# Prologue of the MoE-then-GRU kernel: split GRU weight loads, moved transpose rounds, and the scan started one schedule slot later

A Trainium2 kernel in raw Bass, reviewed for correctness before it was run.

## The reference

~~~python
import numpy as np
import jax
import jax.numpy as jnp
def _softmax(x, axis=-1):
    return jax.nn.softmax(x, axis=axis)
def _gelu(x):
    return jax.nn.gelu(x, approximate=True)
def _silu(x):
    return jax.nn.silu(x)
def _sigmoid(x):
    return jax.nn.sigmoid(x)
def _layernorm(x, axis=-1, eps=1e-05):
    m = jnp.mean(x, axis=axis, keepdims=True)
    v = jnp.var(x, axis=axis, keepdims=True)
    return (x - m) / jnp.sqrt(v + eps)
def _scatter_add(tgt, idx, src, axis=0):
    return tgt.at[idx].add(src)
def _segment_sum(src, seg, n):
    return jax.ops.segment_sum(src, seg, n)
kernel_name = 'mk_cond_resid_d2_seqx_r4_f08289'
def setup_inputs(seed: int=0):
    np.random.seed(seed)
    _w = jnp.asarray
    def _rec_inputs():
        import jax
        import jax.numpy as jnp
        _rk = jax.random.key(seed)
        x = -0.0002928 + 1 * jax.random.normal(jax.random.fold_in(_rk, 1), (8, 512, 256), jnp.float32)
        _lenS = 512 - jax.random.randint(jax.random.fold_in(_rk, 7), (8,), 0, max(1, 512 // 4) + 1, jnp.int32)
        _lenS2 = 512 - jax.random.randint(jax.random.fold_in(_rk, 8), (8,), 0, max(1, 512 // 4) + 1, jnp.int32)
        cond_1024 = 0.0061147 + 1.02565 * jax.random.normal(jax.random.fold_in(_rk, 11), (8, 256), jnp.float32)
        return (x, cond_1024)
    x, cond_1024 = _rec_inputs()
    def _L0_cond_setup():
        import jax, jax.numpy as jnp
        import numpy as np
        D, HS, HE, E, K = (256, 512, 256, 8, 2)
        B, T = (4, 256)
        N_SHARED = 1
        key = jax.random.key(seed)
        ks = jax.random.split(key, 9)
        g = lambda k, shape, s: jax.random.normal(k, shape, jnp.float32) * s
        return {'x': g(ks[0], (B, T, D), 1.0), 't_emb': g(ks[1], (B, D), 1.0), 'router_W': g(ks[2], (2 * D, E), 0.01), 'router_bias': jnp.zeros((E,), jnp.float32), 'w1': g(ks[3], (D, HS), 0.02), 'w3': g(ks[4], (D, HS), 0.02), 'w2': g(ks[5], (HS, D), 0.02), 'W1e': g(ks[6], (E, D, HE), 0.02), 'W2e': g(ks[7], (E, HE, D), 0.02)}
    _L0_cond_all = _L0_cond_setup()
    _L0_cond_in = {k: v for k, v in _L0_cond_all.items() if k in ('router_W', 'router_bias', 'w1', 'w3', 'w2', 'W1e', 'W2e')}
    del _L0_cond_all
    def _L1_cond_setup():
        import jax, jax.numpy as jnp
        import numpy as np
        B, T, C = (64, 128, 256)
        key = jax.random.key(seed)
        ks = jax.random.split(key, 17)
        s_in = 1.0 / np.sqrt(C)
        def lin(kw, kb, fan_in):
            s = 1.0 / np.sqrt(fan_in)
            W = jax.random.uniform(kw, (C, fan_in), jnp.float32, -s, s)
            b = jax.random.uniform(kb, (C,), jnp.float32, -s, s)
            return (W, b)
        Wxz, bxz = lin(ks[0], ks[1], C)
        Whz, bhz = lin(ks[2], ks[3], C)
        Wxr, bxr = lin(ks[4], ks[5], C)
        Whr, bhr = lin(ks[6], ks[7], C)
        Wxh, bxh = lin(ks[8], ks[9], C)
        Whh, bhh = lin(ks[10], ks[11], C)
        Whq, bhq = lin(ks[12], ks[13], C)
        X = jax.random.normal(ks[14], (B, T, C), jnp.float32)
        h0 = jax.random.normal(ks[15], (B, C), jnp.float32)
        return {'X': X, 'h0': h0, 'Wxz': Wxz, 'bxz': bxz, 'Whz': Whz, 'bhz': bhz, 'Wxr': Wxr, 'bxr': bxr, 'Whr': Whr, 'bhr': bhr, 'Wxh': Wxh, 'bxh': bxh, 'Whh': Whh, 'bhh': bhh, 'Whq': Whq, 'bhq': bhq}
    _L1_cond_all = _L1_cond_setup()
    _L1_cond_in = {k: v for k, v in _L1_cond_all.items() if k in ('Wxz', 'bxz', 'Whz', 'bhz', 'Wxr', 'bxr', 'Whr', 'bhr', 'Wxh', 'bxh', 'Whh', 'bhh', 'Whq', 'bhq')}
    del _L1_cond_all
    return {'x': x, 'cond_1024': cond_1024, 'L0_cond_router_W': _L0_cond_in['router_W'], 'L0_cond_router_bias': _L0_cond_in['router_bias'], 'L0_cond_w1': _L0_cond_in['w1'], 'L0_cond_w3': _L0_cond_in['w3'], 'L0_cond_w2': _L0_cond_in['w2'], 'L0_cond_W1e': _L0_cond_in['W1e'], 'L0_cond_W2e': _L0_cond_in['W2e'], 'L1_cond_Wxz': _L1_cond_in['Wxz'], 'L1_cond_bxz': _L1_cond_in['bxz'], 'L1_cond_Whz': _L1_cond_in['Whz'], 'L1_cond_bhz': _L1_cond_in['bhz'], 'L1_cond_Wxr': _L1_cond_in['Wxr'], 'L1_cond_bxr': _L1_cond_in['bxr'], 'L1_cond_Whr': _L1_cond_in['Whr'], 'L1_cond_bhr': _L1_cond_in['bhr'], 'L1_cond_Wxh': _L1_cond_in['Wxh'], 'L1_cond_bxh': _L1_cond_in['bxh'], 'L1_cond_Whh': _L1_cond_in['Whh'], 'L1_cond_bhh': _L1_cond_in['bhh'], 'L1_cond_Whq': _L1_cond_in['Whq'], 'L1_cond_bhq': _L1_cond_in['bhq']}
def reference(x, cond_1024, L0_cond_router_W, L0_cond_router_bias, L0_cond_w1, L0_cond_w3, L0_cond_w2, L0_cond_W1e, L0_cond_W2e, L1_cond_Wxz, L1_cond_bxz, L1_cond_Whz, L1_cond_bhz, L1_cond_Wxr, L1_cond_bxr, L1_cond_Whr, L1_cond_bhr, L1_cond_Wxh, L1_cond_bxh, L1_cond_Whh, L1_cond_bhh, L1_cond_Whq, L1_cond_bhq):
    import jax
    import jax.numpy as jnp
    def _L0_cond_ref(x, t_emb, router_W, router_bias, w1, w3, w2, W1e, W2e):
        import jax, jax.numpy as jnp
        import numpy as np
        D, HS, HE, E, K = (256, 512, 256, 8, 2)
        B, T = (4, 256)
        N_SHARED = 1
        Bb, Tt, C = x.shape
        xf = x.reshape(-1, C)
        tf = jnp.broadcast_to(t_emb[:, None, :], (Bb, Tt, C)).reshape(-1, C)
        N = xf.shape[0]
        shared = jax.nn.silu(xf @ w1) * (xf @ w3) @ w2
        s = jax.nn.sigmoid((jnp.concatenate([xf, tf], axis=-1) @ router_W).astype(jnp.float32))
        sel_scores = s + router_bias
        _, topk_idx = jax.lax.top_k(sel_scores, K)
        s_sel = jnp.take_along_axis(s, topk_idx, axis=1)
        denom = s_sel.sum(axis=1, keepdims=True)
        gates = jnp.where(denom > 1e-09, s_sel / (denom + 1e-09), 1.0 / K).astype(x.dtype)
        combine = jnp.zeros((N, E), x.dtype).at[jnp.arange(N)[:, None], topk_idx].add(gates)
        h = jax.nn.gelu(jnp.einsum('nc,ech->enh', xf, W1e), approximate=False)
        y = jnp.einsum('enh,ehc->enc', h, W2e)
        routed = jnp.einsum('ne,enc->nc', combine, y)
        return ((shared + routed) / (N_SHARED + K)).reshape(Bb, Tt, C)
    def _L1_cond_ref(X, h0, Wxz, bxz, Whz, bhz, Wxr, bxr, Whr, bhr, Wxh, bxh, Whh, bhh, Whq, bhq):
        import jax, jax.numpy as jnp
        import numpy as np
        B, T, C = (64, 128, 256)
        Xz = jnp.einsum('btc,hc->tbh', X, Wxz) + bxz
        Xr = jnp.einsum('btc,hc->tbh', X, Wxr) + bxr
        Xh = jnp.einsum('btc,hc->tbh', X, Wxh) + bxh
        def step(H, xs):
            xz, xr, xh = xs
            Z = jax.nn.sigmoid(xz + H @ Whz.T + bhz)
            R = jax.nn.sigmoid(xr + H @ Whr.T + bhr)
            H_tilda = jnp.tanh(xh + R * H @ Whh.T + bhh)
            H_new = Z * H + (1.0 - Z) * H_tilda
            Y = H_new @ Whq.T + bhq
            return (H_new, Y)
        _, Ys = jax.lax.scan(step, h0, (Xz, Xr, Xh))
        return jnp.transpose(Ys, (1, 0, 2))
    x = x + _L0_cond_ref(x, cond_1024, L0_cond_router_W, L0_cond_router_bias, L0_cond_w1, L0_cond_w3, L0_cond_w2, L0_cond_W1e, L0_cond_W2e)
    x = x + _L1_cond_ref(x, cond_1024, L1_cond_Wxz, L1_cond_bxz, L1_cond_Whz, L1_cond_bhz, L1_cond_Wxr, L1_cond_bxr, L1_cond_Whr, L1_cond_bhr, L1_cond_Wxh, L1_cond_bxh, L1_cond_Whh, L1_cond_bhh, L1_cond_Whq, L1_cond_bhq)
    return x
_drawn_inputs = setup_inputs
def setup_inputs(seed=0):
    import zlib
    import numpy as np
    out = dict(_drawn_inputs(seed))
    spreads = {'L0_cond_router_bias': (0.0, 0.554)}
    factors = {'cond_1024': 2.983,
     'L0_cond_router_W': 8.0,
     'L0_cond_w1': 7.149,
     'L0_cond_w3': 7.03,
     'L0_cond_w2': 7.05,
     'L0_cond_W1e': 4.449,
     'L0_cond_W2e': 4.341,
     'L1_cond_bxz': 47.982,
     'L1_cond_Whz': 4.074,
     'L1_cond_bhz': 52.178,
     'L1_cond_Wxr': 40.356,
     'L1_cond_bxr': 64.0,
     'L1_cond_Whr': 64.0,
     'L1_cond_bhr': 64.0,
     'L1_cond_bxh': 20.631,
     'L1_cond_bhh': 21.956,
     'L1_cond_Whh': 3.397,
     'L1_cond_bhq': 5.762}
    for name, (base, spread) in spreads.items():
        noise = np.random.default_rng([zlib.crc32(name.encode()), seed]).standard_normal(out[name].shape)
        drawn = base * np.exp(spread * noise) if base else spread * noise
        out[name] = jnp.asarray(drawn.astype(out[name].dtype))
    for name, factor in factors.items():
        out[name] = (out[name] * factor).astype(out[name].dtype)
    return out
~~~

## The kernel before

This version passed the check below.

Parts that the change does not touch are left out, as marked.

~~~python
import concourse.bass as bass
from concourse import mybir
from contextlib import ExitStack
def moe_then_gru(nc, x, cond, router_w, router_b, w1, w3, w2, we1, we2,
                 wxz, bxz, whz, bhz, wxr, bxr, whr, bhr, wxh, bxh, whh, bhh, whq, bhq, out):
    F32 = mybir.dt.float32
    F32R = mybir.dt.float32r
    ALU = mybir.AluOpType
    ACT = mybir.ActivationFunctionType
    AX = mybir.AxisListType
    B, T, C = x.shape
    P = 128
    TS = P // B
    NT = T // TS
    KC = C // P
    HS = w1.shape[1]
    NE = we1.shape[0]
    HE = we1.shape[2]
    NSH = HS // P
    NUP = NSH + NE
    NDN = 1 + NE
    NG = 4
    GW = C // NG
    Q = 32
    NI = GW // Q
    GATES = 3
    RW = GATES * GW
    PAIR = 2 * P
    XRING = NT // 2
    FEW = 2
    TOP_K = 2
    SHARE = 1.0 / (1 + TOP_K)
    HALF = TS // 2
    ctx = ExitStack()
    with ctx:
        def sb(name, shape, dtype=F32):
            return ctx.enter_context(nc.sbuf_tensor(name, shape, dtype))
        def sem(name):
            return ctx.enter_context(nc.semaphore(name))
# ... lines 40 to 48 left out
        w3_high = sb("w3_high", [P, KC, HS], F32R)
        w2_sb = sb("w2_sb", [P, NSH, C])
        we1_low = sb("we1_low", [P, NE, KC, HE], F32R)
        we1_high = sb("we1_high", [P, NE, KC, HE], F32R)
        gru_raw = sb("gru_raw", [P, 11, KC, C])
        raw = [gru_raw[:, r, :, :] for r in range(7)]
        ordered = {r: gru_raw[:, 7 + i, :, :] for i, r in enumerate((1, 3, 5, 6))}
        we2_sb = sb("we2_sb", [P, NE, HE // P, C])
        wxT = sb("wxT", [P, KC, NG, RW])
        whT = sb("whT", [P, GATES, NI, C])
        wqT = sb("wqT", [P, NI, C])
        bias_rows = sb("bias_rows", [P, NG, RW])
        bias_q = sb("bias_q", [P, C])
        ident = sb("ident", [P, P])
# ... lines 63 to 75 left out
        okay = sb("okay", [P, NT])
        hid = sb("hid", [P, NSH, PAIR])
        x_high = sb("x_high", [P, 2, 2, KC, P], F32R)
        x_low = sb("x_low", [P, 2, 2, KC, P], F32R)
# ... lines 80 to 82 left out
        hid_e = late_x.rearrange("p (e k t) -> p e k t", e=NE, k=HE // P)
        first_sig = x_all[:, NT // 2 - 4:NT // 2, :].rearrange("p n c -> p (n c)").rearrange("p (u t) -> p u t", u=NSH)
        late_xT = xT_all[:, NT // 2:, :, :].rearrange("p n k t -> p (n k t)")
        x_blocks = xT_all[:, 8:10, :, :]
        w1_raw, w3_raw = (late_xT[:, KC * HS * (2 + i):KC * HS * (3 + i)].rearrange("p (k h) -> p k h", k=KC) for i in range(2))
        bias_h = late_xT[:, 0:NG * RW].rearrange("p (j c) -> p j c", j=NG)
        spent = gru_raw[:, :, :, :].rearrange("p r o c -> p (r o c)")
        xs = spent[:, 0:TS * RW].rearrange("p (t c) -> p t c", t=TS)
        spent = spent[:, TS * RW:]
        later_sig = spent[:, 0:NSH * PAIR].rearrange("p (u t) -> p u t", u=NSH)
        spent = spent[:, NSH * PAIR:]
        xproj = spent[:, 0:NG * RW].rearrange("p (j c) -> p j c", j=NG)
        y_out = spent[:, NG * RW + C:NG * RW + 2 * C]
        yst = spent[:, NG * RW + 2 * C:NG * RW + 3 * C].rearrange("p (i t) -> p i t", i=NI)
        yst_by_sequence = yst.rearrange("p i (b t) -> p i b t", b=B)
        h0_rows = sb("h0_rows", [P, NI, Q])
        t_r = sb("t_r", [P, NI, Q])
        t_z = sb("t_z", [P, NI, Q])
        a_row = sb("a_row", [P, NI, Q])
        t_h = sb("t_h", [P, NI, Q])
        t_rT = sb("t_rT", [P, NI, Q])
        rhT = sb("rhT", [P, NI, B])
        h0T = sb("h0T", [P, NI, Q])
        factors = sb("factors", [P, NI, Q, 2])
        terms = sb("terms", [P, NI, Q, 2])
        hist = sb("hist", [P, TS, NI, B, 2])
        r_bank = ctx.enter_context(nc.psum_tensor("r_bank", [P, 512], F32))
        zc_bank = ctx.enter_context(nc.psum_tensor("zc_bank", [P, 512], F32))
        up_ps = [ctx.enter_context(nc.psum_tensor(f"up_ps{i}", [P, 512], F32)) for i in range(2)]
        dn_ps = [ctx.enter_context(nc.psum_tensor(f"dn_ps{i}", [P, 512], F32)) for i in range(2)]
        misc = ctx.enter_context(nc.psum_tensor("misc", [P, 512], F32))
        aux = ctx.enter_context(nc.psum_tensor("aux", [P, 512], F32))
        r_ps, z_ps, c_ps = r_bank[:, 0:GW], zc_bank[:, 0:GW], zc_bank[:, GW:2 * GW]
        tr_ps = [r_bank, zc_bank]
        by_group = nc.dram_tensor("gate_inputs_by_group", [NG, P, RW], F32, kind="Internal").ap()
        ld_x = [sem(f"ld_x{i}") for i in range(2)]
        ld_router = sem("ld_router")
        ld_h0 = sem("ld_h0")
        ld_gru = sem("ld_gru")
        ld_bias = sem("ld_bias")
        ld_w13 = [sem(f"ld_w13_{i}") for i in range(2)]
        ld_w2 = sem("ld_w2")
        ld_we1 = [sem(f"ld_we1_{i}") for i in range(NE // FEW)]
        ld_we2 = [sem(f"ld_we2_{i}") for i in range(NE // FEW)]
        ident0 = sem("ident0")
        ident_ready = sem("ident_ready")
        consts_ready = sem("consts_ready")
        ordered_done = sem("ordered_done")
        tr_done = sem("tr_done")
        tr_act = sem("tr_act")
        tr_dve = sem("tr_dve")
        ld_late = [sem(f"ld_late{i}") for i in range(2)]
        late_xT_ready = sem("late_xT_ready")
        logits_done = sem("logits_done")
        logits_ready = sem("logits_ready")
        warmed = sem("warmed")
        score_ready = sem("score_ready")
        gates_ready = sem("gates_ready")
        dve_setup = sem("dve_setup")
        bias_ready = sem("bias_ready")
        up_done = sem("up_done")
        sig_done = sem("sig_done")
        silu_done = sem("silu_done")
        shared_ready = sem("shared_ready")
# ... lines 147 to 153 left out
        xp_stored = [sem(f"xp_stored{q}") for q in range(2)]
        xs_first = sem("xs_first")
        xs_second = sem("xs_second")
        bits_set = sem("bits_set")
# ... lines 158 to 164 left out
        x_high_ready = sem("x_high_ready")
        x_split = sem("x_split")
        hT_ready = sem("hT_ready")
        r_done = sem("r_done")
        z_done = sem("z_done")
        c_done = sem("c_done")
        tr_ready = sem("tr_ready")
        tz_ready = sem("tz_ready")
        th_ready = sem("th_ready")
        trT_done = sem("trT_done")
        a_ready = sem("a_ready")
        aT_done = sem("aT_done")
        thT_done = sem("thT_done")
        rhT_ready = sem("rhT_ready")
        yst_ready = sem("yst_ready")
        y_done = sem("y_done")
        kept_busy = sem("kept_busy")
        x1_biased = sem("x1_biased")
        last_kept = sem("last_kept")
        y_ready = sem("y_ready")
        out_stored = sem("out_stored")
        EARLY = 4
        WEIGHTS = [(0, "x", 0), (2, "x", 1), (4, "x", 2), (1, "h", 0), (3, "h", 1), (5, "h", 2), (6, "q", 0)]
        WSCALE = {"x": [1.0, 1.0, 1.0], "h": [1.0, 1.0, 0.5], "q": [1.0]}
        HEAD_TR = [("x", 0), ("x", 1), ("cond", 0)]
        ROUND_TR = [[], [], [("w", 0), ("w", 1)], [("w", 2), ("w", 3)], [("w", 4), ("w", 5)], [("w", 6)], [], []]
        GROUPS = HEAD_TR + sum(ROUND_TR, [])
        NTR = len(GROUPS)
        WEIGHTS_DONE = GROUPS.index(("w", len(WEIGHTS) - 1)) + 1
        gru_w = [wxr, whr, wxz, whz, wxh, whh, whq]
        gate_bx = [bxr, bxz, bxh]
        gate_bh = [bhr, bhz, bhh]
        LDR, LDG = 16 * 3, 16 * 7
        LDB = 16 * (2 * GATES + 1)
        COLS = [slice(i * GW, (i + 1) * GW) for i in range(GATES)]
        def in_round(e):
            sizes = [len(HEAD_TR)] + [len(r) for r in ROUND_TR]
            return range(sum(sizes[:e + 1]), sum(sizes[:e + 2]))
        def evacuate(m):
            kind, i = GROUPS[m]
            src = tr_ps[m % 2]
            if kind == "x":
                return xT_all[:, 2 * i:2 * i + 2, :, :].rearrange("p n k t -> p (n k t)"), src[:, 0:512], 1.0
            if kind == "cond":
                return condT[:, :, :].rearrange("p k t -> p (k t)"), src[:, 0:C], 1.0
            _, part, gate = WEIGHTS[i]
            s = WSCALE[part][gate]
            if part == "x":
                return wxT[:, :, :, COLS[gate]], src[:, 0:KC * C].rearrange("p (k j n) -> p k j n", k=KC, j=NG), s
            if part == "h":
                return whT[:, gate, :, :].rearrange("p k c -> p (k c)"), src[:, 0:KC * C], s
            return wqT[:, :, :].rearrange("p k c -> p (k c)"), src[:, 0:KC * C], s
        def sig(p):
            return first_sig if p == 0 else later_sig
        UNITS = [~0, ~1, ~2, ~3] + list(range(NE))
        NGR = 1 + NE
        UP_MM = 2 * KC * 3
        SPAN = 2 * TS
        FIRST_STEP = 7
        FIRST_R = SPAN - FIRST_STEP - TS
        NPAIR = NT // 2
        PIECES = 2
        PCOLS = GATES * C // PIECES
        PROJ1 = {2: (-2, 0, 0), 3: (-2, 0, 1), 4: (-2, 1, 0), 5: (-2, 1, 1), 18: (-1, 0, 0), 19: (-1, 0, 1), 20: (-1, 1, 0), 21: (-1, 1, 1)}
        X1_2 = {1: -2, 17: -1}
        OUT2 = {2: -4, 18: -3}
        LAST_DOWN2 = {0: -2, 16: -1}
        UP_ORDER = [SPAN - 1] + [r for r in range(SPAN - 1) if r not in OUT2 and r not in LAST_DOWN2]
        SIX_UPS = (4, 12, 14, 20, 22, 24, 26, 28)
        UP_GAP2, begin = {}, 0
        for r in UP_ORDER:
            end = begin + (3 if r in X1_2 else 6 if r in SIX_UPS else 5)
            UP_GAP2[r] = range(begin, end)
            begin = end
        assert begin == len(UNITS) * UP_MM
        def chunks_of(g):
            return NSH if g == 0 else HE // P
        def in_slots(kind, i, tile, count):
            return [(kind, i, tile, part, 0, 2) for part in range(count)]
        FIRST_HALVES = [(0, k, h) for k in range(chunks_of(0)) for h in range(2)]
        NEXT_HALVES = [(g, k, h) for g in range(1, NGR - 1) for k in range(chunks_of(g)) for h in range(2)]
        DOWNS1 = {r: [] for r in range(SPAN)}
        GAP2 = {r: [] for r in range(SPAN)}
        def place_downs(r, tile, halves):
# ... lines 249 to 264 left out
        UP_ACT2 = {3: 0, 6: 1, 8: 2, 10: 3, 13: 4, 15: 5, 20: 6, 22: 7, 24: 8, 26: 9, 28: 10, 31: 11}
        SILU1 = {4: 0, 7: 1, 9: 2, 11: 3}
        HIDDEN1 = {5: 0, 8: 1, 10: 2, 12: 3}
        BIAS2 = {3: (0, -2), 5: (1, -2), 19: (0, -1), 21: (1, -1)}
        FINISH2 = {2: -4, 18: -3}
# ... lines 270 to 276 left out
        LATE_LOADS = NG * 2 * KC + 1
# ... lines 278 to 281 left out
            return xT_all[:, at:at + 2, :, :].rearrange("p n k t -> p (n k t)")
        def x_of(t):
            return x_all[:, t % XRING, :]
        def turn(t, g):
            return NGR * t + g
        def down_bank(g):
            return dn_ps[0] if g % 2 == 1 or g == NE else dn_ps[1]
        def place_of(n, s):
            sp = s + TS * ((n + 1) % 2)
            return (n + 1) // 2 + (sp >= FIRST_STEP), (sp - FIRST_STEP) % SPAN
        def stages(n):
            return 0 <= n < NT, 0 <= n + 1 < NT, 0 <= n - 1 < NT
        def x1_bank(t):
            return misc if t % 2 == 0 else aux
        def last_bank(h):
            return misc if h else aux
        def iterations(body):
            for n in range(NT + 1):
                body(n, *stages(n))
        block = ctx.enter_context(nc.Block())
        @block.sync
        def _(sp):
            def load_x(i, tiles):
                for n in range(tiles.start, tiles.stop):
                    sp.dma_start(x_all[:, n, :], x[:, n * TS:(n + 1) * TS, :]).then_inc(ld_x[i], 16)
            def load_gru(r):
                sp.dma_start(raw[r][:, :, :], gru_w[r].rearrange("(o p) c -> p o c", p=P)).then_inc(ld_gru, 16)
            load_x(0, slice(0, 2))
            sp.dma_start(w1_raw, w1.rearrange("(k p) h -> p k h", p=P)).then_inc(ld_w13[0], 16)
            sp.dma_start(w3_raw, w3.rearrange("(k p) h -> p k h", p=P)).then_inc(ld_w13[1], 16)
            def load_we1(i):
                some = slice(FEW * i, FEW * (i + 1))
                sp.dma_start(we1_raw[:, some], we1[some].rearrange("e (k p) h -> p e k h", p=P)).then_inc(ld_we1[i], 16)
            def load_we2(i):
                some = slice(FEW * i, FEW * (i + 1))
                sp.dma_start(we2_sb[:, some], we2[some].rearrange("e (k p) c -> p e k c", p=P)).then_inc(ld_we2[i], 16)
            load_we1(0)
            load_x(1, slice(2, EARLY))
            sp.dma_start(rw_sb[:, :, :], router_w.rearrange("(k p) e -> p k e", p=P)).then_inc(ld_router, 16)
            sp.dma_start(cond_tok[:, :], cond.rearrange("b (a c) -> b a c", a=1).to_broadcast([B, TS, C])).then_inc(ld_router, 16)
            sp.dma_start(rbias[:, :], router_b.rearrange("(a e) -> a e", a=1).to_broadcast([P, NE])).then_inc(ld_router, 16)
            sp.dma_start(w2_sb[:, :, :], w2.rearrange("(k p) c -> p k c", p=P)).then_inc(ld_w2, 16)
            load_we2(0)
            load_we1(1)
            for r, _, _ in WEIGHTS:
                load_gru(r)
            load_we2(1)
            load_we1(2)
            load_we1(3)
            load_we2(2)
            load_we2(3)
            sp.wait_ge(consts_ready, 1)
            for j in range(NG):
                sp.dma_start(h0_rows[Q * j:Q * j + B, :, :], cond[:, GW * j:GW * (j + 1)].rearrange("b (i q) -> b i q", i=NI)).then_inc(ld_h0, 16)
            for gate in range(GATES):
                for dst, src in ((bias_rows, gate_bx[gate]), (bias_h, gate_bh[gate])):
                    sp.dma_start(dst[:, :, COLS[gate]], src.rearrange("(a j n) -> a j n", a=1, j=NG)
                                 .to_broadcast([P, NG, GW])).then_inc(ld_bias, 16)
            sp.dma_start(bias_q[:, :], bhq.rearrange("(a c) -> a c", a=1).to_broadcast([P, C])).then_inc(ld_bias, 16)
            def load_late(t):
                for j in range(NG):
                    for b in range(2):
                        for k in range(KC):
                            src = x[b::2, t * TS:(t + 1) * TS, k * P + Q * j:k * P + Q * (j + 1)].rearrange("i t c -> t i c")
                            sp.dma_start(x_blocks[Q * j + TS * b:Q * j + TS * (b + 1), t % 2, k, :]
                                         .rearrange("t (i c) -> t i c", i=NG), src).then_inc(ld_late[t % 2], 16)
                sp.dma_start(x_of(t), x[:, t * TS:(t + 1) * TS, :]).then_inc(ld_late[t % 2], 16)
            load_late(EARLY)
            load_late(EARLY + 1)
            def store_inputs(t, q):
                groups = slice(q * NG // PIECES, (q + 1) * NG // PIECES)
                sp.wait_ge(xp_ready, PIECES * t + q + 1)
                sp.dma_start(by_group[groups, :, :].rearrange("j p c -> p j c"), xproj[:, groups, :]).then_inc(xp_stored[q], 16)
            def gate_rows(q, half, done):
                for j in range(q * NG // PIECES, (q + 1) * NG // PIECES):
                    src = by_group[j, :, :].rearrange("(b t) c -> b t c", b=B)[:, half * HALF:(half + 1) * HALF, :]
                    sp.dma_start(xs[Q * j:Q * j + B, half * HALF:(half + 1) * HALF, :], src).then_inc(done, 16)
            for q in range(PIECES):
                store_inputs(0, q)
            sp.wait_ge(xs_zeroed, 1)
            for q in range(PIECES):
                sp.wait_ge(xp_stored[q], 16)
                gate_rows(q, 0, xs_first)
            for q in range(PIECES):
                gate_rows(q, 1, xs_second)
            sp.wait_ge(shared_ready, NSH)
            sp.wait_ge(we1_split, NE)
            def store_out(t):
                sp.wait_ge(y_ready, t + 1)
                sp.dma_start(out[:, t * TS:(t + 1) * TS, :], y_out[:, :]).then_inc(out_stored, 16)
            def store_last():
                for h in range(2):
                    cols = slice(h * P, (h + 1) * P)
                    sp.wait_ge(y_ready, NT + h)
                    sp.dma_start(out[:, (NT - 1) * TS:NT * TS, cols], y_out[:, cols]).then_inc(out_stored, 16)
            def body(n, scan, proj, outs):
                if n % 2 == 0 and n > 0:
                    store_out(n - 2)
                if proj:
                    sp.wait_ge(xs_second, 16 * NG * (n + 1))
                    for q in range(PIECES):
                        store_inputs(n + 1, q)
                    sp.wait_ge(seeded_zc, TS * n + HALF)
                    for q in range(PIECES):
                        sp.wait_ge(xp_stored[q], 16 * (n + 2))
                        gate_rows(q, 0, xs_first)
                if n % 2 == 0 and 0 < n < NT:
                    store_out(n - 1)
                if proj:
                    sp.wait_ge(seeded_zc, TS * (n + 1))
                    for q in range(PIECES):
                        gate_rows(q, 1, xs_second)
                if n % 2 == 0 and n + EARLY + 2 < NT:
                    sp.wait_ge(late_xT_ready, n + 2)
                    load_late(n + EARLY + 2)
                    load_late(n + EARLY + 3)
            iterations(body)
            store_last()
            sp.wait_ge(out_stored, 16 * (NT + 1))
        @block.gpsimd
        def _(pool):
            pool.memset(h0_rows[:, :, :], 0.0).then_inc(ident0, 1)
            pool.memset(ident[:, :], 0.0).then_inc(ident0, 1)
            pool.wait_ge(ident0, 2)
            pool.affine_select(out=ident[:, :], in_=ident[:, :], compare_op=ALU.not_equal, fill=1.0, base=0,
                               pattern=[[-1, P]], channel_multiplier=1).then_inc(ident_ready, 1)
            for e in range(NE):
                pool.memset(rank[:, e:e + 1], float(NE - e)).then_inc(ident0, 1)
            pool.memset(zeros[:, :], 0.0).then_inc(ident0, 1)
            pool.memset(factors[:, :, :, :], 0.0).then_inc(ident0, 1)
            pool.wait_ge(ident0, 2 + NE + 2)
            pool.drain().then_inc(consts_ready, 1)
            pool.wait_ge(ld_gru, LDG)
            for r, w in ordered.items():
                for o in range(KC):
                    pool.tensor_copy(w[:, o, :].rearrange("p (i j c) -> p i j c", i=NI, j=NG),
                                     raw[r][:, o, :].rearrange("p (j i c) -> p i j c", j=NG, i=NI)).then_inc(ordered_done, 1)
            pool.wait_ge(tr_done, WEIGHTS_DONE)
            pool.memset(xs, 0.0).then_inc(xs_zeroed, 1)
        @block.scalar
        def _(act):
            def take(m):
                act.wait_ge(tr_done, m + 1)
                dst, src, s = evacuate(m)
                act.activation(dst, src, ACT.Copy, scale=s).then_inc(tr_act, 1)
            def take_round(e):
                for m in in_round(e):
                    if m % 2 == 0:
                        take(m)
            def score_tanh(i, tiles):
                act.wait_ge(logits_ready, i + 1)
                act.activation(score[:, tiles, :], logits[:, tiles, :], ACT.Tanh, scale=0.5).then_inc(score_ready, 1)
            def consume_up(p, place):
                u, ps = UNITS[place], up_ps[place % 2]
                act.wait_ge(up_done, len(UNITS) * p + place + 1)
                if u < 0:
                    act.activation(sig(p)[:, ~u, :], ps[:, 0:PAIR], ACT.Tanh, scale=0.5).then_inc(sig_done, 1)
                else:
# ... lines 440 to 475 left out
                if t > 0:
                    act.wait_ge(y_done, t)
                act.activation(yst[:, :, :].rearrange("p i (b t) -> p i b t", b=B),
                               hist[:, :, :, :, 1].rearrange("p t i b -> p i b t"), ACT.Copy).then_inc(yst_ready, 1)
            def keep_all_but_last():
                act.wait_ge(hT_ready, NI * TS * NT)
                act.wait_ge(y_done, NT - 1)
                act.activation(yst_by_sequence[:, :, :, 0:TS - 1],
                               hist[:, 0:TS - 1, :, :, 1].rearrange("p t i b -> p i b t"), ACT.Copy).then_inc(yst_ready, 1)
            def copy_x1T(t):
                act.wait_ge(x1T_done, t + 1)
                act.activation(x1T[:, t % 2, :, :].rearrange("p k t -> p (k t)"), x1_bank(t)[:, 0:C], ACT.Copy).then_inc(x1T_ready[t % 2], 1)
            take(0)
            split_x(0)
            split_w13()
            consume_up(0, 0)
            consume_up(0, 1)
            take(2)
            split_we1(0)
            consume_up(0, 2)
            split_we1(1)
            consume_up(0, 3)
            split_we1(2)
            score_tanh(0, slice(0, EARLY))
            for e in range(NE):
                if e + 3 < NE:
                    split_we1(e + 3)
                consume_up(0, NSH + e)
                take_round(e)
                if e == NE - 2:
                    split_x(1)
            copy_x1T(0)
            for r, u in UP_ACT2.items():
                if r < FIRST_R:
                    consume_up(1, u)
            act.wait_ge(xs_first, 16 * NG)
            seed_r(0, 0)
            seed_zc(0, 0)
            def body(n, scan, proj, outs):
                for s in range(TS):
                    p, r = place_of(n, s)
                    last = s + 1 == TS
                    after = (n, s + 1) if scan and not last else (n + 1, 0) if proj and last else None
                    if scan:
                        for i in range(NI):
                            if i == 0:
                                act.wait_ge(r_done, TS * n + s + 1)
                            act.activation(t_r[:, i, :], r_ps[:, i * Q:(i + 1) * Q], ACT.Tanh, scale=0.5).then_inc(tr_ready, 1)
                        act.wait_ge(z_done, TS * n + s + 1)
                        act.activation(t_z[:, :, :].rearrange("p i q -> p (i q)"), z_ps, ACT.Tanh, scale=0.5).then_inc(tz_ready, 1)
                    if after:
                        if s + 1 == HALF:
                            act.wait_ge(xs_second, 16 * NG * (n + 1))
                        if last:
                            act.wait_ge(xs_first, 16 * NG * (n + 2))
                        seed_r(*after)
                    if scan:
# ... lines 533 to 547 left out
                    if 0 <= p < NPAIR and r in UP_ACT2:
                        consume_up(p, UP_ACT2[r])
                    if 0 < p + 1 < NPAIR and r == X_HIGH2:
                        split_x(p + 1)
# ... lines 552 to 555 left out
        def _(dve):
# ... lines 557 to 607 left out
            def gate_biases():
                dve.wait_ge(ld_bias, LDB)
                for gate in range(GATES):
                    dve.tensor_tensor(bias_rows[:, :, COLS[gate]], bias_rows[:, :, COLS[gate]], bias_h[:, :, COLS[gate]], ALU.add).then_inc(bias_ready, 1)
            def shared_silu(p, u):
                dve.wait_ge(sig_done, NSH * p + u + 1)
                dve.scalar_tensor_tensor(sig(p)[:, u, :], sig(p)[:, u, :], 1.0, up_ps[u % 2][:, 0:PAIR], ALU.add, ALU.mult)\
                   .then_inc(silu_done, 1)
            def shared_hidden(p, u):
                dve.wait_ge(silu_done, NSH * p + u + 1)
                dve.tensor_tensor(hid[:, u, :], sig(p)[:, u, :], up_ps[u % 2][:, PAIR:2 * PAIR], ALU.mult).then_inc(shared_ready, 1)
            def split_x(p):
# ... lines 620 to 672 left out
            def shared(p, u):
                shared_silu(p, u)
                shared_hidden(p, u)
            def late_xT(t):
                dve.wait_ge(ld_late[t % 2], 16 * LATE_LOADS * ((t - EARLY) // 2 + 1))
# ... lines 678 to 695 left out
            accumulate(0, 0)
            for op in ops[len(ops) // 2:]:
                op()
            split_we1(3)
            for e in range(2, NE):
                if e + 2 < NE:
                    split_we1(e + 2)
                take_round(e)
                accumulate(0, e - 1)
                if e == 4:
                    gate_biases()
                if e == 5:
                    dve.wait_ge(ld_h0, 16 * NG)
                    link(dve.transpose(h0T[:, :, :].rearrange("p i q -> p (i q)"), h0_rows[:, :, :].rearrange("p i q -> p (i q)")))
                    for i in range(NI):
                        dve.tensor_copy(hist[:, TS - 1, i, :, 1], h0T[:, i, 0:B]).then_inc(hT_ready, 1)
                if e == NE - 2:
                    split_x(1)
            accumulate(0, NE - 1)
            accumulate(0, NE)
            accumulate(1, 0)
            shared_silu(1, 0)
            for q in range(PIECES):
                add_bias(0, q)
            shared_hidden(1, 0)
            shared_silu(1, 1)
            shared_hidden(1, 1)
            for g in range(1, NGR):
                if [r for r in range(FIRST_R) if (g, -1) in ADD2.get(r, ())]:
                    accumulate(1, g)
            def late_routing(p, r):
                if r == BASE1 and EARLY <= 2 * p + 2 < NT:
                    add_base(p, slice(2 * p + 2, 2 * p + 4))
                if r in ROUTE_AHEAD1:
                    first_tile, places, before = 2 * p + 2, ROUTE_AHEAD1, 0
                elif r in ROUTE1:
                    first_tile, places, before = 2 * p, ROUTE1, len(ROUTE_AHEAD1)
                else:
                    return
                if EARLY <= first_tile < NT:
                    ops = route(slice(first_tile, first_tile + 2))
                    assert len(ops) == len(ROUTE_AHEAD1) + len(ROUTE1)
                    for at, place in enumerate(places):
                        if place == r:
                            ops[before + at]()
            def body(n, scan, proj, outs):
                for s in range(TS):
                    old = hist[:, (s - 1) % TS, :, :, 1]
                    g = NI * (TS * n + s)
                    p, r = place_of(n, s)
                    if scan:
                        for i in range(NI):
# ... lines 748 to 754 left out
                        dve.transpose(factors[:, :, :, 1].rearrange("p i q -> p (i q)"), a_row[:, :, :].rearrange("p i q -> p (i q)"))\
                           .then_inc(aT_done, 1)
                    if 0 <= p < NPAIR and r in SILU1:
                        shared_silu(p, SILU1[r])
                    if 0 <= p < NPAIR and r in HIDDEN1:
                        shared_hidden(p, HIDDEN1[r])
                    if r in BIASED1 and 0 <= 2 * p + BIASED1[r] < NT:
                        add_output_bias(2 * p + BIASED1[r])
# ... lines 763 to 783 left out
                        late_xT(2 * p + 2 + LATE_XT2[r])
                    if 0 < p + 1 < NPAIR and r == X_LOW2:
                        split_x(p + 1)
            iterations(body)
            finish_last()
        @block.tensor
        def _(pe):
            pe.wait_ge(ident_ready, 1)
            pe.wait_ge(consts_ready, 1)
            def warm(count):
                for _ in range(count):
                    pe.matmul(aux[:, 0:P], zeros[:, :], zeros[:, :], start=True, stop=True).then_inc(warmed, 1)
            def transposes(m):
                kind, i = GROUPS[m]
                if m >= 2:
                    pe.wait_ge(tr_act if m % 2 == 0 else tr_dve, m // 2)
                if kind == "x":
                    pe.wait_ge(ld_x[i], 16 * 2)
                    blocks = [x_all[:, 2 * i + n, k * P:(k + 1) * P] for n in range(2) for k in range(KC)]
                elif kind == "cond":
                    pe.wait_ge(ld_router, LDR)
                    blocks = [cond_tok[:, k * P:(k + 1) * P] for k in range(KC)]
                else:
                    r, part, _ = WEIGHTS[i]
                    if part == "x":
                        pe.wait_ge(ld_gru, LDG)
                    else:
                        pe.wait_ge(ordered_done, KC * (list(ordered).index(r) + 1))
                    w = raw[r] if part == "x" else ordered[r]
                    blocks = [w[:, o, k * P:(k + 1) * P] for k in range(KC) for o in range(KC)]
                for at, blk in enumerate(blocks):
                    last = pe.transpose(tr_ps[m % 2][:, at * P:(at + 1) * P], blk, ident[:, :])
                last.then_inc(tr_done, 1)
            def early_logits():
                pe.wait_ge(tr_act, 2)
                pe.wait_ge(tr_dve, 1)
                for k in range(KC):
                    product(misc, NT * NE, NE, condT[:, k, :], rw_sb[:, KC + k, :], k == 0, k == KC - 1)
                for i in range(EARLY):
                    for k in range(KC):
                        last = product(misc, i * NE, NE, xT_all[:, i, k, :], rw_sb[:, k, :], k == 0, k == KC - 1)
                last.then_inc(logits_done, 1)
            def set_bits():
                pe.wait_ge(tr_act, (NTR + 1) // 2)
                pe.wait_ge(tr_dve, NTR // 2)
                for ps in (r_bank, zc_bank):
                    pe.matmul(ps[:, 0:2 * GW], zeros[:, :], zeros[:, 0:2 * GW], start=True, stop=True).then_inc(bits_set, 1)
            def product(ps, col, cols, lhsT, rhs, first, last):
                for j in reversed(range(NG)):
                    done = pe.matmul(ps[Q * j:Q * (j + 1), col:col + cols], lhsT[:, Q * j:Q * (j + 1)], rhs,
                                     start=first, stop=last, tile_position=(0, Q * j), skip_group_check=True)
                return done
            def up(p, m):
                place, half, k, product3 = m // UP_MM, m % UP_MM // (3 * KC), m % (3 * KC) // 3, m % 3
                u = UNITS[place]
                if p == 0 and place < NSH and m % (3 * KC) == 0:
                    pe.wait_ge(w13_split, 2 * (place // 2) + half + 1)
                if m % UP_MM == 0:
# ... lines 842 to 845 left out
                    if place < 2:
                        if p > 0:
                            pe.wait_ge(gelu_ready, NE * p - 1 + place)
                    elif place < 2 + NSH:
                        pe.wait_ge(shared_ready, NSH * p + place - 1)
                    else:
                        pe.wait_ge(gelu_ready, NE * p + place - NSH - 1)
                low_w, low_x = product3 == 2, product3 == 1
                if u < 0:
# ... lines 855 to 863 left out
            def down(t, g, k, begin=0, end=2, full=False):
# ... lines 865 to 880 left out
                if g == 0:
                    if t % 2 == 0 and begin == 0:
                        pe.wait_ge(shared_ready, NSH * (t // 2) + k + 1)
                    lhsT, w = hid[:, k, cols], w2_sb[:, k, :]
                else:
# ... lines 886 to 953 left out
            def fill_rest(p, r, scan):
# ... lines 955 to 958 left out
                for m in ups:
                    up(pair, m)
                for kind, g, tile, part, begin, end in GAP2[r]:
                    t = 2 * p + tile
                    if kind == "down" and 0 <= t < NT:
                        down(t, g, part, begin, end)
                    elif kind == "out" and 0 <= t < NT - 1:
                        output(t, part)
                if scan and r in UP_GAP2 and not ups:
                    keep_busy()
                if r in LOGITS2 and EARLY <= 2 * p + 2 + LOGITS2[r][0] < NT:
                    tile_logits(2 * p + 2 + LOGITS2[r][0], LOGITS2[r][1])
            def gate_product(ps, gate, lhsT, k):
                for j in reversed(range(NG)):
                    done = pe.matmul(ps[Q * j:Q * j + B, :], lhsT[:, k, :], whT[:, gate, k, j * GW:(j + 1) * GW], start=False,
                                     stop=(k == NI - 1), tile_position=(0, Q * j), skip_group_check=True)
# ... lines 975 to 986 left out
            warm(16)
            for place in range(NSH):
                unit(0, place)
                if place == 1:
# ... lines 991 to 994 left out
            for e in range(NE):
                unit(0, NSH + e)
                downs = [(0, e)]
                for at in range(max(len(ROUND_TR[e]), len(downs))):
                    if at < len(ROUND_TR[e]):
                        transposes(m)
                        m += 1
                    if at < len(downs):
                        whole_down(*downs[at])
            for k in range(NSH - 1):
                down(1, 0, k, full=True)
            whole_down(0, NE)
            down(1, 0, NSH - 1, full=True)
            for m in range(UP_MM // 2):
                up(1, m)
# ... lines 1010 to 1017 left out
            set_bits()
            for r in range(6, FIRST_R):
                for _, g, tile, k, begin, end in DOWNS1[r]:
                    down(2 + tile, g, k, begin, end, full=True)
            for m in range(2 * UP_MM, UP_GAP2[FIRST_R].start):
                up(1, m)
            def body(n, scan, proj, outs):
# ... lines 1025 to 1050 left out
_INS = ['x', 'cond_1024', 'L0_cond_router_W', 'L0_cond_router_bias', 'L0_cond_w1', 'L0_cond_w3', 'L0_cond_w2',
# ... lines 1052 to 1054 left out
def kernel(**inputs):
# ... lines 1056 to 1060 left out
    for name in _INS:
        a = np.ascontiguousarray(inputs[name])
        arrays[f"in_{name}"] = a
        args.append(nc.dram_tensor(f"in_{name}", a.shape, mybir.dt.from_np(a.dtype), kind="ExternalInput").ap())
    args.append(nc.dram_tensor("out_0", arrays["in_x"].shape, mybir.dt.float32, kind="ExternalOutput").ap())
# ... lines 1066 to 1069 left out
~~~

## The change

The change shortens the head of the kernel. The GRU weights load under two semaphores, so the input-side weights can be transposed before the recurrent ones arrive, and the expert loads and transpose rounds are reordered to match. `FIRST_STEP` drops from 7 to 6, so one more slot of the second pair's MoE work runs before the first scan step and every later slot falls one step earlier. The Vector prologue becomes a loop over `SILU1` and `HIDDEN1` up to `FIRST_R`, so it follows that constant. ScalarE consumes each expert's up product before it splits a later expert's weights.

~~~diff
--- before.py
+++ after.py
@@ -117,9 +117,10 @@
         by_group = nc.dram_tensor("gate_inputs_by_group", [NG, P, RW], F32, kind="Internal").ap()
         ld_x = [sem(f"ld_x{i}") for i in range(2)]
         ld_router = sem("ld_router")
         ld_h0 = sem("ld_h0")
-        ld_gru = sem("ld_gru")
+        ld_gru_x = sem("ld_gru_x")
+        ld_gru_h = sem("ld_gru_h")
         ld_bias = sem("ld_bias")
         ld_w13 = [sem(f"ld_w13_{i}") for i in range(2)]
         ld_w2 = sem("ld_w2")
         ld_we1 = [sem(f"ld_we1_{i}") for i in range(NE // FEW)]
@@ -186,16 +187,16 @@
         EARLY = 4
         WEIGHTS = [(0, "x", 0), (2, "x", 1), (4, "x", 2), (1, "h", 0), (3, "h", 1), (5, "h", 2), (6, "q", 0)]
         WSCALE = {"x": [1.0, 1.0, 1.0], "h": [1.0, 1.0, 0.5], "q": [1.0]}
         HEAD_TR = [("x", 0), ("x", 1), ("cond", 0)]
-        ROUND_TR = [[], [], [("w", 0), ("w", 1)], [("w", 2), ("w", 3)], [("w", 4), ("w", 5)], [("w", 6)], [], []]
+        ROUND_TR = [[], [], [("w", 0), ("w", 1)], [("w", 2)], [("w", 3), ("w", 4)], [("w", 5), ("w", 6)], [], []]
         GROUPS = HEAD_TR + sum(ROUND_TR, [])
         NTR = len(GROUPS)
         WEIGHTS_DONE = GROUPS.index(("w", len(WEIGHTS) - 1)) + 1
         gru_w = [wxr, whr, wxz, whz, wxh, whh, whq]
         gate_bx = [bxr, bxz, bxh]
         gate_bh = [bhr, bhz, bhh]
-        LDR, LDG = 16 * 3, 16 * 7
+        LDR, LDX, LDH = 16 * 3, 16 * 3, 16 * 4
         LDB = 16 * (2 * GATES + 1)
         COLS = [slice(i * GW, (i + 1) * GW) for i in range(GATES)]
         def in_round(e):
             sizes = [len(HEAD_TR)] + [len(r) for r in ROUND_TR]
@@ -219,9 +220,9 @@
         UNITS = [~0, ~1, ~2, ~3] + list(range(NE))
         NGR = 1 + NE
         UP_MM = 2 * KC * 3
         SPAN = 2 * TS
-        FIRST_STEP = 7
+        FIRST_STEP = 6
         FIRST_R = SPAN - FIRST_STEP - TS
         NPAIR = NT // 2
         PIECES = 2
         PCOLS = GATES * C // PIECES
@@ -303,10 +304,10 @@
         def _(sp):
             def load_x(i, tiles):
                 for n in range(tiles.start, tiles.stop):
                     sp.dma_start(x_all[:, n, :], x[:, n * TS:(n + 1) * TS, :]).then_inc(ld_x[i], 16)
-            def load_gru(r):
-                sp.dma_start(raw[r][:, :, :], gru_w[r].rearrange("(o p) c -> p o c", p=P)).then_inc(ld_gru, 16)
+            def load_gru(r, loaded):
+                sp.dma_start(raw[r][:, :, :], gru_w[r].rearrange("(o p) c -> p o c", p=P)).then_inc(loaded, 16)
             load_x(0, slice(0, 2))
             sp.dma_start(w1_raw, w1.rearrange("(k p) h -> p k h", p=P)).then_inc(ld_w13[0], 16)
             sp.dma_start(w3_raw, w3.rearrange("(k p) h -> p k h", p=P)).then_inc(ld_w13[1], 16)
             def load_we1(i):
@@ -322,12 +323,16 @@
             sp.dma_start(rbias[:, :], router_b.rearrange("(a e) -> a e", a=1).to_broadcast([P, NE])).then_inc(ld_router, 16)
             sp.dma_start(w2_sb[:, :, :], w2.rearrange("(k p) c -> p k c", p=P)).then_inc(ld_w2, 16)
             load_we2(0)
             load_we1(1)
-            for r, _, _ in WEIGHTS:
-                load_gru(r)
+            for r, part, _ in WEIGHTS:
+                if part == "x":
+                    load_gru(r, ld_gru_x)
+            load_we1(2)
             load_we2(1)
-            load_we1(2)
+            for r, part, _ in WEIGHTS:
+                if part != "x":
+                    load_gru(r, ld_gru_h)
             load_we1(3)
             load_we2(2)
             load_we2(3)
             sp.wait_ge(consts_ready, 1)
@@ -361,8 +366,9 @@
             sp.wait_ge(xs_zeroed, 1)
             for q in range(PIECES):
                 sp.wait_ge(xp_stored[q], 16)
                 gate_rows(q, 0, xs_first)
+            sp.wait_ge(xs_first, 16 * NG)
             for q in range(PIECES):
                 gate_rows(q, 1, xs_second)
             sp.wait_ge(shared_ready, NSH)
             sp.wait_ge(we1_split, NE)
@@ -410,9 +416,9 @@
             pool.memset(zeros[:, :], 0.0).then_inc(ident0, 1)
             pool.memset(factors[:, :, :, :], 0.0).then_inc(ident0, 1)
             pool.wait_ge(ident0, 2 + NE + 2)
             pool.drain().then_inc(consts_ready, 1)
-            pool.wait_ge(ld_gru, LDG)
+            pool.wait_ge(ld_gru_h, LDH)
             for r, w in ordered.items():
                 for o in range(KC):
                     pool.tensor_copy(w[:, o, :].rearrange("p (i j c) -> p i j c", i=NI, j=NG),
                                      raw[r][:, o, :].rearrange("p (j i c) -> p i j c", j=NG, i=NI)).then_inc(ordered_done, 1)
@@ -497,11 +503,11 @@
             consume_up(0, 3)
             split_we1(2)
             score_tanh(0, slice(0, EARLY))
             for e in range(NE):
+                consume_up(0, NSH + e)
                 if e + 3 < NE:
                     split_we1(e + 3)
-                consume_up(0, NSH + e)
                 take_round(e)
                 if e == NE - 2:
                     split_x(1)
             copy_x1T(0)
@@ -717,10 +723,13 @@
             shared_silu(1, 0)
             for q in range(PIECES):
                 add_bias(0, q)
             shared_hidden(1, 0)
-            shared_silu(1, 1)
-            shared_hidden(1, 1)
+            for r in range(5, FIRST_R):
+                if r in SILU1:
+                    shared_silu(1, SILU1[r])
+                if r in HIDDEN1 and HIDDEN1[r] > 0:
+                    shared_hidden(1, HIDDEN1[r])
             for g in range(1, NGR):
                 if [r for r in range(FIRST_R) if (g, -1) in ADD2.get(r, ())]:
                     accumulate(1, g)
             def late_routing(p, r):
@@ -805,9 +814,9 @@
                     blocks = [cond_tok[:, k * P:(k + 1) * P] for k in range(KC)]
                 else:
                     r, part, _ = WEIGHTS[i]
                     if part == "x":
-                        pe.wait_ge(ld_gru, LDG)
+                        pe.wait_ge(ld_gru_x, LDX)
                     else:
                         pe.wait_ge(ordered_done, KC * (list(ordered).index(r) + 1))
                     w = raw[r] if part == "x" else ordered[r]
                     blocks = [w[:, o, k * P:(k + 1) * P] for k in range(KC) for o in range(KC)]
~~~

## The check

The check is the build for the chip, then a run in the instruction-level simulator with its race detector on. The run must end, and the outputs must be finite and agree with the reference within bounds. The ways it can end:

A. it passes
B. a data race: two accesses to the same memory (SBUF, PSUM or DRAM) that nothing orders, a PSUM bank conflict among them
C. a semaphore race: a wait that different increments can meet, or an increment or clear that is not ordered with a wait and can change what the wait sees
D. deadlock or hang: instructions wait on each other for ever, whether the build finds the cycle, the simulator stops, or the run times out
E. NaN or inf turns up in an output or on the way
F. wrong values: finite, but they differ from the reference by more than the check allows
G. a read of memory that was never written or still holds another tile's data, or an access out of bounds
H. the build refuses the kernel: no space, an operand or instruction that the hardware rules do not allow, or a check of the builder such as low-precision accumulation
I. the chip stops the program with an error

## The review, before the run

**Slot arithmetic.** `FIRST_R = SPAN - FIRST_STEP - TS` goes from 9 to 10, and `place_of(0, 0)` gives (1, 10). Slot r=9 of pair 1 must therefore move into every engine's prologue.
- ScalarE: `UP_ACT2` below 10 still means places 0, 1 and 2, at r=3, 6 and 8.
- VectorE: the loop issues silu(1,1) at r=7, hidden(1,1) at r=8 and, newly, silu(1,2) at r=9. The `accumulate(1, g)` loop follows.
- TensorE: `DOWNS1[9]` joins the downs loop. `UP_GAP2[10].start` is 44 where `UP_GAP2[9].start` was 39.

**Cross-engine order in that prologue (least trusted).** After `set_bits()`, TensorE runs the downs of r=6..9. Only then does it run `for m in range(2 * UP_MM, UP_GAP2[FIRST_R].start): up(1, m)`. Place 2 of pair 1 is m=24..35, so all of it comes after the downs.

The new silu(1,2) waits for `sig_done` of 7. That increment comes from ScalarE's `consume_up(1, 2)`, which waits for `up_done` of 12+2+1 = 15, raised by m=35. VectorE therefore cannot pass silu(1,2) until TensorE has finished every prologue down.

The content of `DOWNS1` is hidden but can be bounded.
- `NEXT_HALVES` holds 7 groups of 4 halves, 28 in all, for g=1..7.
- `PROJ1` owns the first gap of r=2..5. Tile 1's g=0 downs are issued by hand earlier. `LAST_DOWN2` puts g=8 at r=16.
- The 28 halves therefore sit in about r=6..15, near three per slot. This agrees with 36 halves per tile over 12 free gaps.
- Four slots then hold about 11 or 12 halves. Halves 0-3 are g=1, 4-7 are g=2 and 8-11 are g=3, so g=3 of tile 1 begins by r=9.

`down_bank` puts g=1 and g=3 both in `dn_ps[0]`. down(1,3) must wait until VectorE has evacuated group (1,1); without that wait TensorE would overwrite a bank still to be read. But accumulate(1,1) stands after silu(1,2) in VectorE's in-order stream.

The cycle:
- TensorE at down(1,3) waits for accumulate(1,1).
- VectorE at silu(1,2) waits for `sig_done` 7.
- ScalarE at `consume_up(1, 2)` waits for `up_done` 15.
- `up_done` 15 lies behind down(1,3) on TensorE.

The old code stopped at hidden(1,1). Its silu needs only m<24, which presumably is issued before `set_bits()`, so the accumulates were reachable. Putting them before silu(1,2), or the ups of place 2 before the downs, would break the cycle. The remaining doubt is whether the hidden placement is light enough to keep g=3 out of r=9.

**Weight semaphores: safe.** `ld_gru_x` gets three loads (r=0,2,4), 48 against `LDX`. `ld_gru_h` gets four (r=1,3,5,6), 64 against `LDH`. The pool copies exactly 1, 3, 5 and 6.

**Transposes: safe.** Groups m=3..9 keep their even/odd owners. Rounds are 3,4 / 5 / 6,7 / 8,9, and both consumers use `in_round`. The bank waits on `tr_act` and `tr_dve` at m//2 are met in earlier rounds or earlier in the same one.

**Overlays in `gru_raw`: safe.** `xs` is cleared after `WEIGHTS_DONE`. `later_sig` is first written after up(1,0), which follows all transposes on TensorE.

**ScalarE reorder: safe.** Splits 0..2 precede the loop, and split e+3 still precedes consuming expert e+3.

**Added `xs_first` wait: safe.** Four group loads of 16 give 64 = `16 * NG`, and nothing before the wait depends on the second half.

**One-step shift in the body.** Projection of tile n+1 moves to s=8..11 and finish of tile n-1 to s=8. The SP order of stores and gate rows still fits. Route, logits and late-transpose slots are hidden; one at r=9 would be skipped for pair 1, giving wrong values or a hang.

**Numerics.** No arithmetic changed.

Chances: A 0.15, B 0.03, C 0.01, D 0.75, E 0.01, F 0.03, G 0.01, H 0.01, I 0.00.
Forecast: D.

## The result

The version deadlocked.

~~~text
DeadlockException: Deadlock detected!
simulate(): machine quiescent with 42 timeline(s) still parked — deadlock:
  core 0 I-1294: parked on SemWait { wait: SyncWait { sync_type: semaphore, id: 135, ant_name: Some("up_done"), wait_mode: sem_ge_imm, wait_value: Some(15), wait_reg: None }, receive_overhead_ns: 8 }
  core 0 I-1296: parked on DeviceAcquire { device: Engine { engine: Activation, component: WAIT_STAGE }, role: OTHER, parts: DeviceParts { mask: 65535, mode: 0 } }
  core 0 I-143: parked on SemWait { wait: SyncWait { sync_type: semaphore, id: 146, ant_name: Some("xp_ready"), wait_mode: sem_ge_imm, wait_value: Some(3), wait_reg: None }, receive_overhead_ns: 0 }
  core 0 I-22258: parked on DeviceAcquire { device: Engine { engine: PE, component: WAIT_STAGE }, role: OTHER, parts: DeviceParts { mask: 65535, mode: 0 } }
  core 0 I-22258: parked on SemWait { wait: SyncWait { sync_type: semaphore, id: 141, ant_name: Some("acc_done"), wait_mode: sem_ge_imm, wait_value: Some(11), wait_reg: None }, receive_overhead_ns: 29 }
  core 0 I-22259: parked on DeviceAcquire { device: Engine { engine: PE, component: WAIT_STAGE }, role: OTHER, parts: DeviceParts { mask: 65535, mode: 0 } }
  core 0 I-22260: parked on DeviceAcquire { device: Engine { engine: PE, component: WAIT_STAGE }, role: OTHER, parts: DeviceParts { mask: 65535, mode: 0 } }
  core 0 I-22262: parked on DeviceAcquire { device: Engine { engine: PE, component: WAIT_STAGE }, role: OTHER, parts: DeviceParts { mask: 65535, mode: 0 } }
  core 0 I-22263: parked on DeviceAcquire { device: Engine { engine: PE, component: WAIT_STAGE }, role: OTHER, parts: DeviceParts { mask: 65535, mode: 0 } }
  core 0 I-22264: parked on DeviceAcquire { device: Engine { engine: PE, component: WAIT_STAGE }, role: OTHER, parts: DeviceParts { mask: 65535, mode: 0 } }
  core 0 I-22265: parked on DeviceAcquire { device: Engine { engine: PE, component: WAIT_STAGE }, role: OTHER, parts: DeviceParts { mask: 65535, mode: 0 } }
  core 0 I-22266: parked on DeviceAcquire { device: Engine { engine: PE, component: WAIT_STAGE }, role: OTHER, parts: DeviceParts { mask: 65535, mode: 0 } }
  core 0 I-22272: parked on DeviceAcquire { device: Engine { engine: PE, compone
~~~

## The repair

A later version passed the same check. Against the failing version:

~~~diff
--- before.py
+++ after.py
@@ -718,26 +718,26 @@
                 if e == NE - 2:
                     split_x(1)
             accumulate(0, NE - 1)
             accumulate(0, NE)
             accumulate(1, 0)
             shared_silu(1, 0)
             for q in range(PIECES):
                 add_bias(0, q)
             shared_hidden(1, 0)
-            for r in range(5, FIRST_R):
-                if r in SILU1:
-                    shared_silu(1, SILU1[r])
-                if r in HIDDEN1 and HIDDEN1[r] > 0:
-                    shared_hidden(1, HIDDEN1[r])
+            shared_silu(1, 1)
+            shared_hidden(1, 1)
             for g in range(1, NGR):
                 if [r for r in range(FIRST_R) if (g, -1) in ADD2.get(r, ())]:
                     accumulate(1, g)
+            for r in range(FIRST_R):
+                if SILU1.get(r, 0) > 1:
+                    shared_silu(1, SILU1[r])
             def late_routing(p, r):
                 if r == BASE1 and EARLY <= 2 * p + 2 < NT:
                     add_base(p, slice(2 * p + 2, 2 * p + 4))
                 if r in ROUTE_AHEAD1:
                     first_tile, places, before = 2 * p + 2, ROUTE_AHEAD1, 0
                 elif r in ROUTE1:
                     first_tile, places, before = 2 * p, ROUTE1, len(ROUTE_AHEAD1)
                 else:
                     return
~~~

## Which parts matter

Each of these was run through the same check:

- only the part of the repair at lines 727 to 731 (from `for r in range(5, FIRST_R):`) of the failing version: deadlocked, as before
- only the part of the repair at lines 735 to 735 (from `def late_routing(p, r):`) of the failing version: deadlocked, as before

## Why

**The fault.** VectorE's prologue puts a Sigmoid-Linear-Unit step that depends on late TensorE work ahead of the accumulate TensorE needs first. The lines are `for r in range(5, FIRST_R):` with `shared_silu(1, SILU1[r])`, placed before the loop that calls `accumulate(1, g)`.

`FIRST_STEP = 6` makes `FIRST_R` 32 - 6 - 16 = 10. The loop now reaches r=9, where `SILU1` holds place 2. So VectorE's order is silu(1,1), hidden(1,1), silu(1,2), and only then accumulate(1,1).

**Order on each engine.**
- TensorE: after `set_bits()` it issues the downs of r=6..9. Then comes `for m in range(2 * UP_MM, UP_GAP2[FIRST_R].start): up(1, m)`, which is m=24..43. Place 2 is m=24..35.
- VectorE: silu(1,2) waits for `sig_done` NSH*1 + 2 + 1 = 7. The accumulates of tile 1 from g=1 stand after it.
- ScalarE: `consume_up(1, 2)`, at r=8 of `UP_ACT2`, waits for `up_done` 12 + 2 + 1 = 15. Its activation is the one that raises `sig_done` to 7.

**The message.** ScalarE's I-1294 is parked on `up_done` 15, which is `consume_up(1, 2)`. TensorE's I-22258 is parked on `acc_done` 11. Taking one increment per accumulate, tile 0 gives nine and accumulate(1,0) the tenth, so 11 is accumulate(1,1).

By `down_bank`, groups 1 and 3 share `dn_ps[0]`, so this wait fits down(1,3), which needs the bank freed. The cycle closes:
- TensorE waits for accumulate(1,1).
- VectorE cannot reach accumulate(1,1) past silu(1,2).
- silu(1,2) waits for ScalarE.
- ScalarE waits for up units that TensorE issues after the parked down.

The SP engine's `xp_ready` 3 is `store_inputs(1, 0)`, the projection of tile 1. That is a consequence.

**The repair.** It restores the two plain calls for place 1 and adds, after the accumulates, `for r in range(FIRST_R):` with `if SILU1.get(r, 0) > 1:`. That still issues silu(1,2) exactly once, now behind accumulate(1,1). TensorE gets its bank, finishes the downs, issues the ups of place 2, and ScalarE and VectorE proceed. This removes the cycle itself.

**The single parts.** Both edits are needed.
- With only lines 727 to 731 replaced, silu(1,2) is issued nowhere. The body begins pair 1 at r=10, where `HIDDEN1` asks for hidden(1,2). That waits for `silu_done` 7, with six increments made and silu(1,3) only at r=11. The run deadlocked; this path to it follows from the code, as that run's parked waits are not printed.
- With only the insertion before `late_routing`, the early silu(1,2) remains and the original cycle stands. That run deadlocked too.

The semaphore split, the transpose rounds, the load order, the added `xs_first` wait and the ScalarE reorder are untouched by the repair, and that version passed.

**Not settled.** The body of `down`, the contents of `DOWNS1` and the increments inside `accumulate` are left out, so naming down(1,3) is an inference from the count 11. The printed tool text breaks off before any VectorE entry, so its wait on `sig_done` 7 is derived from the code.

## On a chip

It would most likely hang on a chip too: the waits form a true cycle, and the Trainium skill's TensorE page says VectorE and ScalarE queues are strict FIFO and that TensorE pulls only weight loads ahead, never a matmul. The debugging-hangs page lists unsatisfiable semaphore waits as a cause of hangs, reported as a timeout; no chip run is shown.

## The review in hindsight

The forecast and the cause were right. The deciding step was "VectorE therefore cannot pass silu(1,2) until TensorE has finished every prologue down", followed by the question whether any such down needs an accumulate that stands after silu(1,2). The estimate that g=3 of tile 1 begins by r=9 rested on a density argument over hidden lists; the printed wait on `acc_done` 11 agrees with it.

Of the two cures named, putting the accumulates before silu(1,2) is what the passing version does. Moving the ups of place 2 ahead of the downs was not run. The reservation about hidden route, logits or transpose slots at r=9 came to nothing: the repaired version keeps `FIRST_STEP = 6` and passes without touching them.

## What to carry to other kernels

When a schedule constant moves a slot from a steady loop into a hand-written prologue, list the new prologue order on every engine and check each wait against where its producer stands in that engine's own order. A step moved earlier on one in-order engine must not wait, even through a third engine, on work that its partner issues after needing a later step of the first. Also check that each step at the boundary is issued exactly once: restoring the old prologue here without reissuing the moved step deadlocked as well.
